# A change to a kernel

A Trainium2 kernel in raw Bass. Each change is traced through the code before it is run; then its result is given, and at the end why.

## The inputs

From the reference program:

~~~python
kernel_name = 'mk_seq_postln_d1_jaxref_r8_d150b4'
~~~

The reference program's inputs, by name, type and shape:

~~~text
L0_attn_x: float32 [16, 512, 128]
L0_attn_gamma: float32 [128]
L0_attn_w_q: float32 [128, 128]
L0_attn_w_kv: float32 [128, 256]
L0_attn_w_out: float32 [128, 128]
L0_ffn_w1_w: float32 [512, 128]
L0_ffn_w1_s: float32 [512]
L0_ffn_w2_w: float32 [512, 128]
L0_ffn_w2_s: float32 [512]
L0_ffn_h1_w: float32 [512, 512]
L0_ffn_h1_s: float32 [512]
L0_ffn_h2_w: float32 [512, 512]
L0_ffn_h2_s: float32 [512]
L0_ffn_w3_w: float32 [128, 512]
L0_ffn_w3_s: float32 [128]
~~~

## The kernel

This version passes the check below. Parts that the changes do not touch are left out, as marked.

~~~python
from contextlib import ExitStack
import concourse.bass as bass
from concourse import mybir
F32 = mybir.dt.float32
F32R = mybir.dt.float32r
ALU = mybir.AluOpType
ACT = mybir.ActivationFunctionType
AX = mybir.AxisListType
P = 128
H, DH = 8, 16
MAIN, PROD8, ONE, LIN = 128, 128, 136, 137
FEAT, DUP, HEAD = 153, 153, 160
SIG, DEN = 16, 17
VS = DH + 1
KV = P + H * VS
REST = FEAT - MAIN
LN_EPS, DEN_EPS, NORM_EPS = 1e-5, 1e-5, 1e-12
FRONT, MIDDLE, FFN, TAIL = range(4)
RING = (
    ("stateT", MIDDLE, 0), ("restT", MIDDLE, 1), ("xT", FRONT, 2), ("acc0", MIDDLE, 0), ("acc1", MIDDLE, 1),
    ("kv0", FRONT, 3), ("kv1", FRONT, 2), ("kv2", FRONT, 3), ("kv3", FRONT, 2), ("qT", FRONT, 0), ("out", MIDDLE, 1),
    ("sq0", FRONT, 2), ("sq1", FRONT, 1), ("rest0", FRONT, 3), ("sq2", FRONT, 0), ("sq3", FRONT, 2), ("sq4", FRONT, 1),
    ("rest1", FRONT, 3), ("sq5", FRONT, 0), ("sq6", FRONT, 2), ("state", FRONT, 1), ("sq7", FRONT, 3))
FPS = (
    ("a0", FFN, 0), ("b0", FFN, 1), ("a1", FFN, 2), ("b1", FFN, 3), ("a2", FFN, 0), ("b2", FFN, 1), ("a3", FFN, 2),
    ("b3", FFN, 3), ("yT", TAIL, 0), ("two0", FFN, 1), ("two1", FFN, 2), ("two2", FFN, 3), ("two3", FFN, 0),
    ("three0", FFN, 1), ("three1", FFN, 3), ("three2", FFN, 2), ("x1T", MIDDLE, 0), ("three3", FFN, 1), ("y", FFN, 3))
def is_positive(count):
    return not isinstance(count, int) or count > 0
def bank_of(table, what):
    return next(b for w, _, b in table if w == what)
def writes_before(table, batches, t, what, bank=None):
    if not isinstance(t, int):
        full = max(stage for _, stage, _ in table)
        per_step = sum(bank in (None, b) for _, _, b in table)
        return per_step * (t - full) + writes_before(table, batches, full, what, bank)
    at = [w for w, _, _ in table].index(what)
    return sum(bank in (None, b) and (step < t or n < at) and 0 <= step - stage < batches
               for step in range(t + 1) for n, (_, stage, b) in enumerate(table))
def build(nc, x, w_q, w_kv, w_out, w1t, w2t, h1t, h2t, w3t, scales, consts, sel_d, out):
    B, N, D = x.shape
    HID = w1t.shape[1]
    NT = N // P
    KT = HID // P
    assert D == P and H * DH == P and NT == 4 and KT == 4 and B % 2 == 0
    x_d = x.rearrange("b (p j) d -> b p j d", j=NT)
    out_d = out.rearrange("b (p j) d -> b p j d", j=NT)
    with ExitStack() as ctx:
        def sb(name, shape, dt=F32):
            return ctx.enter_context(nc.sbuf_tensor(name, shape, dt))
        def sem(name):
            return ctx.enter_context(nc.semaphore(name))
        ring = ctx.enter_context(nc.psum_tensor("ring", [P, 4, 512], F32))
        fps = ctx.enter_context(nc.psum_tensor("fps", [P, 4, 512], F32))
# ... lines 55 to 61 left out
        ident = const[:, 0:P]
# ... lines 63 to 74 left out
        WN = oh2 + KT * HID
        LOADS = (3, 1, 1)
        w_parts = ((0, oh1), (oh1, oh2), (oh2, WN))
        w_hi = sb("w_hi", [P, WN], F32R)
        w_raw = sb("w_raw", [P, WN])
        x_b = [sb(f"x_b{p}", [P, NT, D]) for p in range(2)]
        sq = sb("sq", [P, NT, D])
        ss = sb("ss", [P, NT])
        ssc = sb("ssc", [P, NT])
        rn = sb("rn", [P, NT])
        xn = sb("xn", [P, NT, D])
        xnT_hi = sb("xnT_hi", [P, N], F32R)
        xnT_lo = sb("xnT_lo", [P, N], F32R)
        v_one = sb("v_one", [P, NT, H, 2 * DH])
        phi_k = sb("phi_k", [P, NT, H, HEAD])
        k_half = sb("k_half", [P, 2, H])
        k_mid = sb("k_mid", [P, 2, H, DH])
        qT = [sb(f"qT{g}", [P, N], F32R) for g in range(2)]
        phiT = sb("phiT", [P, H, N])
# ... lines 94 to 122 left out
        lo_sum = sb("lo_sum", [1, 1])
        consts_loaded, scales_loaded, sel_loaded = sem("consts_loaded"), sem("scales_loaded"), sem("sel_loaded")
        sel_ready = sem("sel_ready")
        qkv_w_loaded, w_out_loaded = sem("qkv_w_loaded"), sem("w_out_loaded")
        ffn_w_loaded = [sem(f"ffn_w_loaded{n}") for n in range(3)]
        x_loaded = [sem(f"x_loaded{p}") for p in range(2)]
        stored = sem("stored")
        consts_set = sem("consts_set")
        qkv_w_ready = sem("qkv_w_ready")
        w_hi_ready = [sem(f"w_hi_ready{part}") for part in range(3)]
        lo_sums_ready, lo_sums_added, lo_sum_ready = (sem(n) for n in ("lo_sums_ready", "lo_sums_added", "lo_sum_ready"))
        sq_ready, ss_ready, ssc_ready, rn_ready, xn_ready = (
            sem(n) for n in ("sq_ready", "ss_ready", "ssc_ready", "rn_ready", "xn_ready"))
        x_hi_ready, q_hi_ready, q_lo_ready = sem("x_hi_ready"), sem("q_hi_ready"), sem("q_lo_ready")
        ring_full = sem("ring_full")
        ring_free = [sem(f"ring_free{b}") for b in range(4)]
        phi_k_ready, k_half_ready, k_mid_ready, k_small_ready = (
            sem(n) for n in ("phi_k_ready", "k_half_ready", "k_mid_ready", "k_small_ready"))
        st_rest_ready, sum_copied = sem("st_rest_ready"), sem("sum_copied")
# ... lines 142 to 153 left out
        def peeled(step, t):
            step(t, t % 2, *(0 <= t - stage < B for stage in range(4)))
        def steps_from_2(eng, step):
            peeled(step, 2)
            with eng.Fori(0, B // 2 - 2) as r:
                for half in range(2):
                    step(2 * r + 3 + half, (1 + half) % 2, True, True, True, True)
            for t in range(B - 1, B + 3):
                peeled(step, t)
        def written(table, t, what):
            return writes_before(table, B, t, what) + 1
        def read(table, t, what):
            return writes_before(table, B, t, what, bank_of(table, what)) + 1
        def is_step(t, n):
            return isinstance(t, int) and t == n
        def round_weights(eng, ops, part):
            a, b = w_parts[part]
            eng.wait_ge(ffn_w_loaded[part], 16 * LOADS[part])
            for c in range(a, b, N):
                op = ops.tensor_copy(w_hi[:, c:c + N], w_raw[:, c:c + N])
            op.then_inc(w_hi_ready[part], 1)
        def products(eng, j):
            base = phi_k[:, j, :, LIN:LIN + DH]
            part, (hs, hn), (es, en) = base.ap[0], base.ap[1], base.ap[2]
            fixed = bass.AP(base.tensor, base.offset, [part, [hs, hn], [0, 7], [es, en]])
            moved = bass.AP(base.tensor, base.offset + es, [part, [hs, hn], [1, 7], [es, en]])
            out = phi_k[:, j, :, DH:MAIN].rearrange("p h (s e) -> p h s e", e=DH)
            return eng.tensor_tensor(out, fixed, moved, ALU.mult)
        @block.sync
        def _(sp):
            sp.dma_start(x_b[0][:, :, :], x_d[0]).then_inc(x_loaded[0], 16)
            sp.dma_start(w_qkv_raw[:, 0:2 * P], w_kv).then_inc(qkv_w_loaded, 16)
            sp.dma_start(w_qkv_raw[:, 2 * P:], w_q).then_inc(qkv_w_loaded, 16)
            def load_ffn_weights(part, *weights):
                for o, w in weights:
                    k, n = w.shape[0] // P, w.shape[1]
                    sp.dma_start(w_raw[:, o:o + k * n].rearrange("p (k n) -> p k n", k=k),
                                 w.rearrange("(k p) n -> p k n", p=P)).then_inc(ffn_w_loaded[part], 16)
            def step(t, par, front, middle, ffn, tail):
                if front and not is_step(t, B - 1):
                    if middle:
                        sp.wait_ge(ring_free[bank_of(RING, "out")], read(RING, t, "out"))
                    sp.dma_start(x_b[1 - par][:, :, :],
                                 x_d[bass.ds(t + 1, 1)].rearrange("b p j d -> (b p) j d")
                                 ).then_inc(x_loaded[1 - par], 16)
                if tail:
                    sp.wait_ge(out_ready, t - 2)
                    sp.dma_start(out_d[bass.ds(t - 3, 1)].rearrange("b p j d -> (b p) j d"), o_b[:, :, :])\
                        .then_inc(stored, 16)
            load_ffn_weights(0, (o1, w1t), (o2, w2t), (o3, w3t))
            sp.dma_start(sel_raw[:, :], sel_d).then_inc(sel_loaded, 16)
            peeled(step, 0)
            load_ffn_weights(1, (oh1, h1t))
            load_ffn_weights(2, (oh2, h2t))
            sp.dma_start(w_o[:, :], w_out).then_inc(w_out_loaded, 16)
            peeled(step, 1)
            steps_from_2(sp, step)
            sp.wait_ge(stored, 16 * B)
        @block.tensor
        def _(pe):
            def bank_wait(table, free, t, what):
                before = read(table, t, what) - 1
                if is_positive(before):
                    pe.wait_ge(free[bank_of(table, what)], before)
            def transpose_x(t):
                pe.wait_ge(xn_ready, t + 1)
                bank_wait(RING, ring_free, t, "xT")
                for j in range(NT):
                    mm = nc.tensor.transpose(ring[:, bank_of(RING, "xT"), j * P:(j + 1) * P], xn[:, j, :], ident)
                mm.then_inc(ring_full, 1)
                if is_step(t, 0):
                    keep_busy(256)
                    keep_busy(256)
            def project_kv(t, j):
                if j == 0:
                    pe.wait_ge(ring_free[bank_of(RING, "xT")], read(RING, t, "xT"))
                    if is_step(t, 0):
                        pe.wait_ge(qkv_w_ready, 7)
                bank_wait(RING, ring_free, t, f"kv{j}")
                for n, (x_part, w_part) in enumerate(((xnT_hi, w_qkv_hi), (xnT_hi, w_qkv_lo), (xnT_lo, w_qkv_hi))):
                    mm = nc.tensor.matmul(ring[:, bank_of(RING, f"kv{j}"), 0:KV], x_part[:, j * P:(j + 1) * P],
                                          w_part[:, 0:KV], start=(n == 0), stop=(n == 2))
                mm.then_inc(ring_full, 1)
            def project_q(t):
                bank_wait(RING, ring_free, t, "qT")
                for n, (x_part, w_part) in enumerate(((xnT_hi, w_qkv_hi), (xnT_hi, w_qkv_lo), (xnT_lo, w_qkv_hi))):
                    mm = nc.tensor.matmul(ring[:, bank_of(RING, "qT"), :], w_part[:, KV:], x_part[:, :],
                                          start=(n == 0), stop=(n == 2))
                mm.then_inc(ring_full, 1)
            def wait_q_lo(t, g):
                if g == 0:
                    pe.wait_ge(q_lo_ready, t + 1)
                else:
                    pe.wait_ge(ring_free[bank_of(RING, "qT")], read(RING, t, "qT"))
            def sums_of_q(t, f):
                g, l = f // 4, f % 4
# ... lines 250 to 256 left out
            def rest_of_q(t, g):
                wait_q_lo(t, g)
                bank_wait(RING, ring_free, t, f"rest{g}")
                nc.tensor.matmul(ring[:, bank_of(RING, f"rest{g}"), :], sel[:, 4 * P:5 * P], qT[g][:, :],
                                 start=True, stop=True).then_inc(ring_full, 1)
            def state(t):
                bank = bank_of(RING, "state")
                bank_wait(RING, ring_free, t, "state")
                for g in range(2):
                    for j in range(NT):
# ... lines 267 to 269 left out
                        for hh in range(4):
                            mm = nc.tensor.matmul(ring[32 * hh:32 * hh + 32, bank, g * FEAT:(g + 1) * FEAT],
                                                  v_one[:, j, 4 * g + hh, :], phi_k[:, j, 4 * g + hh, 0:FEAT],
                                                  start=(j == 0 and g == 0), stop=(j == NT - 1),
                                                  skip_group_check=True)
                mm.then_inc(ring_full, 1)
            def transpose_state(t):
                pe.wait_ge(ring_free[bank_of(RING, "state")], read(RING, t - 1, "state"))
                bank_wait(RING, ring_free, t, "stateT")
                for g in range(2):
                    mm = nc.tensor.transpose(ring[:, bank_of(RING, "stateT"), g * P:(g + 1) * P],
                                             st[:, g, 0:MAIN], ident)
                mm.then_inc(ring_full, 1)
            def transpose_rest(t):
                pe.wait_ge(st_rest_ready, t)
                bank_wait(RING, ring_free, t, "restT")
                nc.tensor.transpose(ring[:, bank_of(RING, "restT"), 0:P],
                                    st_rest[:, :, :, :].rearrange("p g j f -> p (g j f)"), ident).then_inc(ring_full, 1)
            def apply_main(t):
                pe.wait_ge(ring_free[bank_of(RING, "stateT")], read(RING, t, "stateT"))
                for g in range(2):
                    bank_wait(RING, ring_free, t, f"acc{g}")
                for g in range(2):
                    for hh in range(4):
                        f = 4 * (hh // 2) + 2 * g + hh % 2
                        if (g, hh) == (1, 3):
                            pe.wait_ge(ring_free[bank_of(RING, "restT")], read(RING, t, "restT"))
                        nc.tensor.matmul(ring[32 * hh:32 * hh + 32, bank_of(RING, f"acc{g}"), :],
                                         w_main[:, g * P + 32 * hh:g * P + 32 * hh + 32], phiT[:, f, :],
                                         start=True, stop=False)
            def apply_rest(t):
                for g in range(2):
                    rows = slice(64 * g, 64 * g + 64)
                    for q in range(2):
                        heads = slice(64 * q, 64 * q + 64)
                        mm = nc.tensor.matmul(ring[heads, bank_of(RING, f"acc{g}"), :], w_rest[rows, heads],
                                              restq[q][rows, :], start=False, stop=True)
                    mm.then_inc(ring_full, 1)
            def project_out(t):
                pe.wait_ge(att_ready, t)
                bank_wait(RING, ring_free, t, "out")
                for j in range(NT):
                    mm = nc.tensor.matmul(ring[:, bank_of(RING, "out"), j * P:(j + 1) * P],
# ... lines 313 to 328 left out
            def layer1(t, m, in_full):
                for what, o in ((f"a{m}", o1), (f"b{m}", o2)):
                    bank_wait(FPS, f_free, t, what)
                    if what == "a0":
                        pe.wait_ge(f_free[bank_of(FPS, "x1T")], read(FPS, t - 1, "x1T"))
                    product(bank_of(FPS, what), o + m * P, x1T[0][:, :], x1T[1][:, :], True, True, in_full)\
                        .then_inc(f_full, 1)
# ... lines 336 to 350 left out
            def layer2(t, m, tiles, in_full):
                hidden(t, f"two{m}", oh1, HID, 0, None, m, tiles, in_full)
            def layer3(t, m, tiles, in_full):
                hidden(t, f"three{m}", oh2, HID, 1, "two", m, tiles, in_full)
            def layer4(t, tiles, in_full):
                hidden(t, "y", o3, D, 0, "three", 0, tiles, in_full)
# ... lines 357 to 363 left out
            def steps_with(in_full):
                def step(t, par, front, middle, ffn, tail):
# ... lines 366 to 378 left out
                        sums_of_q(1, 6)
                        state(1)
                        sums_of_q(1, 7)
                    if middle:
                        transpose_state(t)
                        transpose_rest(t)
                    if front:
                        transpose_x(t)
                    if ffn:
                        layer1(t, 2, in_full)
                        layer1(t, 3, in_full)
                    if middle:
                        apply_main(t)
                        apply_rest(t)
# ... lines 393 to 458 left out
                return step
            def keep_busy(columns):
                ones = v_one[:, :, :, :].rearrange("p j h e -> p (j h e)")
                nc.tensor.matmul(fps[:, 0, 0:columns], ones[:, 0:P], ones[:, 0:columns], start=True, stop=True)
            pe.wait_ge(consts_set, 1)
            for columns in (512, 512, 512, 256):
                keep_busy(columns)
            pe.wait_ge(consts_loaded, 16)
            def second_step():
                transpose_state(1)
                transpose_rest(1)
                transpose_x(1)
                apply_main(1)
                apply_rest(1)
                for j in range(NT):
                    project_kv(1, j)
                project_q(1)
                pe.wait_ge(w_out_loaded, 16)
                project_out(1)
                sums_of_q(1, 0)
                sums_of_q(1, 1)
                rest_of_q(1, 0)
                pe.wait_ge(lo_sums_ready, 3)
                nc.tensor.matmul(fps[0:1, 3, 0:3], half_c, lo_sums[:, :], start=True, stop=True)\
                    .then_inc(lo_sums_added, 1)
                sums_of_q(1, 2)
# ... lines 485 to 495 left out
        def _(act):
            def square(t, par):
                act.wait_ge(x_loaded[par], 8 * (t + 2 - par))
                if is_positive(t):
                    act.wait_ge(ss_ready, t)
                nc.scalar.activation(sq[:, :, :], x_b[par][:, :, :], ACT.Square).then_inc(sq_ready, 1)
            def ring_copy(t, what, out, in_, scale=1.0, last=True):
                act.wait_ge(ring_full, written(RING, t, what))
                op = nc.scalar.activation(out, in_, ACT.Copy, scale=scale)
                if last:
                    op.then_inc(ring_free[bank_of(RING, what)], 1)
            def x_hi(t):
                act.wait_ge(ring_full, written(RING, t, "xT"))
                nc.scalar.activation(xnT_hi[:, :], ring[:, bank_of(RING, "xT"), :], ACT.Copy).then_inc(x_hi_ready, 1)
            def copy_kv(t, j):
                bank = ring[:, bank_of(RING, f"kv{j}"), :]
                k = bank[:, 0:P].rearrange("p (h e) -> p h e", e=DH)
                v = bank[:, P:KV].rearrange("p (h e) -> p h e", e=VS)
                ring_copy(t, f"kv{j}", phi_k[:, j, :, LIN:LIN + DH], k, last=False)
                ring_copy(t, f"kv{j}", phi_k[:, j, :, DUP:HEAD], k[:, :, 0:HEAD - DUP], last=False)
                ring_copy(t, f"kv{j}", v_one[:, j, :, 0:VS], v)
            def copy_q(t):
                act.wait_ge(ring_full, written(RING, t, "qT"))
                bank = ring[:, bank_of(RING, "qT"), :]
                nc.scalar.activation(qT[0][0:64, :], bank[0:64, :], ACT.Copy).then_inc(q_hi_ready, 1)
                nc.scalar.activation(qT[1][64:P, :], bank[64:P, :], ACT.Copy).then_inc(q_hi_ready, 1)
            def square_sums(t, *tiles):
                for f in tiles:
                    act.wait_ge(ring_full, written(RING, t, f"sq{f}"))
                    bank = bank_of(RING, f"sq{f}")
                    nc.scalar.activation(phiT[:, f, :], ring[:, bank, :], ACT.Square).then_inc(ring_free[bank], 1)
            def square_rest(t, g):
                bank = bank_of(RING, f"rest{g}")
                act.wait_ge(ring_full, written(RING, t, f"rest{g}"))
                nc.scalar.activation(restq[g][:, :], ring[:, bank, :], ACT.Square, bias=shift_c)\
                    .then_inc(ring_free[bank], 1)
            def x1_hi(t):
                act.wait_ge(f_full, written(FPS, t, "x1T"))
                nc.scalar.activation(x1T[0][:, :], fps[:, bank_of(FPS, "x1T"), :], ACT.Copy).then_inc(x1hi_ready, 1)
# ... lines 535 to 543 left out
            def state_copy(t):
                ring_copy(t, "state", st[:, :, :].rearrange("p g f -> p (g f)"),
                          ring[:, bank_of(RING, "state"), 0:2 * FEAT])
            def load_table(function, source=half_c):
                nc.scalar.activation(table_use[:, :], source, function)
# ... lines 549 to 554 left out
            def gate_hi(t, m):
                act.wait_ge(f_free[bank_of(FPS, f"b{m}")], read(FPS, t, f"b{m}"))
                nc.scalar.activation(hid[0][0][:, m, :], h32[:, m, :], ACT.Copy).then_inc(hi_ready, 1)
            def gelu(t, layer, m):
                what = f"{('two', 'three')[layer]}{m}"
                act.wait_ge(f_full, written(FPS, t, what))
                scale = (hs1_c, hs2_c)[layer][:, m:m + 1]
                bank = bank_of(FPS, what)
                nc.scalar.activation(hid[1 - layer][0][:, m, :], fps[:, bank, :], ACT.Gelu, scale=scale)\
                    .then_inc(gelu_hi_ready, 1)
                nc.scalar.activation(fps[:, bank, :], fps[:, bank, :], ACT.Gelu, scale=scale)\
                    .then_inc(gelu_ready, 1)
            def copy_y(t):
                act.wait_ge(f_full, written(FPS, t, "y"))
                nc.scalar.activation(yT[:, :], fps[:, bank_of(FPS, "y"), :], ACT.Copy, scale=s3_c)\
                    .then_inc(f_free[bank_of(FPS, "y")], 1)
            def step(t, par, front, middle, ffn, tail):
# ... lines 572 to 584 left out
                    square_sums(t - 1, 7)
                if ffn and not is_step(t, 2):
                    silu(t, 1)
                if middle:
                    ring_copy(t, "stateT", w_main[:, :], ring[:, bank_of(RING, "stateT"), 0:2 * P], half_c)
                    ring_copy(t, "restT", w_rest[:, :], ring[:, bank_of(RING, "restT"), 0:P])
                if front:
                    x_hi(t)
                if is_step(t, 0):
                    act.wait_ge(sel_loaded, 16)
                    nc.scalar.activation(sel[:, :], sel_raw[:, :], ACT.Copy).then_inc(sel_ready, 1)
                if is_step(t, 1):
                    weights_low_bits(1, 0)
                if ffn:
                    gate_hi(t, 0)
                    silu(t, 2)
# ... lines 601 to 632 left out
                    square_rest(t, 0)
                    square_sums(t, 2)
                if is_step(t, 1):
                    x1_hi(t)
                if ffn:
                    gelu(t, 1, 1)
                if front and not is_step(t, B - 1):
                    square(t + 1, 1 - par)
                if front and not is_step(t, 1):
                    square_sums(t, 3)
                if ffn:
                    gelu(t, 1, 2)
                if middle and not is_step(t, 1):
# ... lines 646 to 655 left out
                if middle:
                    load_table(ACT.Silu)
            act.dma_start(col[:, :], scales).then_inc(scales_loaded, 16)
            act.dma_start(const[:, :], consts).then_inc(consts_loaded, 16)
            act.wait_ge(consts_set, 1)
            load_table(ACT.Square, v_one[:, 0, 0, 0:1])
            square(0, 0)
            act.wait_ge(consts_loaded, 16)
            peeled(step, 0)
            peeled(step, 1)
            act.wait_ge(scales_loaded, 16)
            steps_from_2(act, step)
        @block.vector
        def _(dve):
            def sum_squares(t):
                dve.wait_ge(sq_ready, t + 1)
                nc.vector.tensor_reduce(ss[:, :], sq[:, :, :], AX.X, ALU.add).then_inc(ss_ready, 1)
                dve.wait_ge(ss_ready, t + 1)
                if is_positive(t):
                    dve.wait_ge(rn_ready, t)
                nc.vector.tensor_scalar(ssc[:, :], ss[:, :], NORM_EPS ** 2, 1.0 / D, ALU.max, ALU.mult)\
                    .then_inc(ssc_ready, 1)
            def phi_k_main(t, j):
                dve.wait_ge(ring_free[bank_of(RING, f"kv{j}")], read(RING, t, f"kv{j}"))
                products(nc.vector, j).then_inc(phi_k_ready, 1)
            def x_lo(t):
                bank = bank_of(RING, "xT")
                dve.wait_ge(x_hi_ready, t + 1)
                nc.vector.tensor_tensor(xnT_lo[:, :], ring[:, bank, :], xnT_hi[:, :].bitcast(F32), ALU.subtract)\
                    .then_inc(ring_free[bank], 1)
            def q_lo(t):
                bank = bank_of(RING, "qT")
                dve.wait_ge(q_hi_ready, 2 * t + 1)
                nc.vector.tensor_tensor(qT[0][64:P, :], ring[0:64, bank, :], qT[0][0:64, :].bitcast(F32), ALU.subtract)\
                    .then_inc(q_lo_ready, 1)
                dve.wait_ge(q_hi_ready, 2 * t + 2)
                nc.vector.tensor_tensor(qT[1][0:64, :], ring[64:P, bank, :], qT[1][64:P, :].bitcast(F32),
                                        ALU.subtract).then_inc(ring_free[bank], 1)
            def normalise(t):
                for g in range(2):
                    bank = bank_of(RING, f"acc{g}")
                    dve.wait_ge(ring_full, written(RING, t, f"acc{g}"))
                    nc.vector.transpose(num_tok[:, g * N:(g + 1) * N], ring[:, bank, :]).then_inc(ring_free[bank], 1)
                num = num_tok.rearrange("p (g b e) -> p g b e", g=2, e=32)
                for g in range(2):
                    dve.wait_ge(ring_free[bank_of(RING, f"acc{g}")], read(RING, t, f"acc{g}"))
                nc.vector.tensor_scalar(den[:, :, :], num[:, :, :, DEN], DEN_EPS, None, ALU.max).then_inc(den_ready, 1)
                dve.wait_ge(den_ready, t)
                nc.vector.reciprocal(rden[:, :, :], den[:, :, :]).then_inc(rden_ready, 1)
                dve.wait_ge(rden_ready, t)
                nc.vector.tensor_tensor(att_tok.rearrange("p (b g e) -> p g b e", g=2, e=DH), num[:, :, :, 0:DH],
                                        rden[:, :, :].unsqueeze(3).to_broadcast([P, 2, N // 32, DH]), ALU.mult)\
                    .then_inc(att_tok_ready, 1)
                dve.wait_ge(att_tok_ready, t)
                nc.vector.transpose(att[:, :], att_tok).then_inc(att_ready, 1)
# ... lines 711 to 754 left out
            def gate_mult(t, m):
                a, b = f"a{m}", f"b{m}"
                dve.wait_ge(f_full, written(FPS, t, b))
                dve.wait_ge(f_free[bank_of(FPS, a)], read(FPS, t, a))
                nc.vector.scalar_tensor_tensor(out=h32[:, m, :], in0=fps[:, bank_of(FPS, b), :],
                                               scalar=s2_c[:, m:m + 1], in1=gate[:, m % 2, :], op0=ALU.mult,
                                               op1=ALU.mult).then_inc(f_free[bank_of(FPS, b)], 1)
            def gate_lo(t, m):
                dve.wait_ge(hi_ready, KT * (t - 2) + m + 1)
                nc.vector.tensor_tensor(hid[0][1][:, m, :], h32[:, m, :], hid[0][0][:, m, :].bitcast(F32),
                                        ALU.subtract).then_inc(split_ready, 1)
            def gelu_tile(t, layer, m):
                bank = bank_of(FPS, f"{('two', 'three')[layer]}{m}")
                hi, lo = hid[1 - layer][0][:, m, :], hid[1 - layer][1][:, m, :]
                dve.wait_ge(gelu_ready, 2 * KT * (t - 2) + KT * layer + m + 1)
                nc.vector.tensor_tensor(lo, fps[:, bank, :], hi.bitcast(F32), ALU.subtract)\
                    .then_inc(f_free[bank], 1)
            def step(t, par, front, middle, ffn, tail):
                if ffn:
                    gate_mult(t, 0)
                    gate_mult(t, 1)
                if front:
                    x_lo(t)
                if ffn:
                    gate_lo(t, 0)
                    gate_mult(t, 2)
                    gate_lo(t, 1)
                    gate_mult(t, 3)
                    gate_lo(t, 2)
                    gate_lo(t, 3)
                if middle:
                    normalise(t)
                if tail:
                    sum_z(t, 1 - par)
                if ffn:
                    gelu_tile(t, 0, 0)
                if front:
                    phi_k_main(t, 0)
                if ffn:
                    gelu_tile(t, 0, 1)
                if front:
                    q_lo(t)
                if ffn:
                    gelu_tile(t, 0, 2)
                if middle:
                    sum_x1(t, 1 - par)
                if ffn:
                    gelu_tile(t, 0, 3)
                if front:
                    phi_k_main(t, 1)
                if ffn:
                    gelu_tile(t, 1, 0)
                if middle:
                    norm_scale(t - 1, x1p, mv, rstd, mv_ready, rstd_ready, x1[1 - par], x1_ready)
                if front:
                    phi_k_main(t, 2)
                if ffn:
                    gelu_tile(t, 1, 1)
                if front:
                    phi_k_main(t, 3)
                if ffn:
                    gelu_tile(t, 1, 2)
                if middle:
                    x1_lo(t)
                if front and not is_step(t, B - 1):
                    sum_squares(t + 1)
                if ffn:
                    gelu_tile(t, 1, 3)
                if tail:
                    if is_positive(t - 3):
                        dve.wait_ge(stored, 16 * (t - 3))
                    norm_scale(t - 3, z, zmv, zrstd, zmv_ready, zrstd_ready, o_b, out_ready)
            def square_sums(t, f):
                bank = bank_of(RING, f"sq{f}")
                dve.wait_ge(ring_full, written(RING, t, f"sq{f}"))
                nc.vector.tensor_copy(phiT[:, f, :], ring[:, bank, :]).then_inc(sum_copied, 1)
                dve.wait_ge(sum_copied, 1)
                nc.vector.tensor_tensor(phiT[:, f, :], phiT[:, f, :], ring[:, bank, :], ALU.mult)\
                    .then_inc(ring_free[bank], 1)
            def first_step():
                x_lo(0)
                phi_k_main(0, 0)
                phi_k_main(0, 1)
                q_lo(0)
                phi_k_main(0, 2)
                phi_k_main(0, 3)
                sum_squares(1)
                square_sums(0, 6)
            def second_step():
                round_weights(dve, nc.vector, 0)
                round_weights(dve, nc.vector, 1)
                x_lo(1)
                round_weights(dve, nc.vector, 2)
                normalise(1)
                phi_k_main(1, 0)
                sum_x1(1, 0)
                q_lo(1)
                norm_scale(0, x1p, mv, rstd, mv_ready, rstd_ready, x1[0], x1_ready)
                dve.wait_ge(lo_sums_added, 1)
                nc.vector.tensor_reduce(lo_sum[:, :], fps[0:1, 3, 0:3], AX.X, ALU.add).then_inc(lo_sum_ready, 1)
                phi_k_main(1, 1)
                x1_lo(1)
                phi_k_main(1, 2)
                phi_k_main(1, 3)
                sum_squares(2)
# ... lines 860 to 862 left out
            w_v = w_qkv[:, P:KV].rearrange("p (h e) -> p h e", e=VS)
            nc.vector.tensor_scalar(w_qkv[:, 0:P], w_qkv_raw[:, 0:P], gam_c, None, ALU.mult).then_inc(qkv_w_ready, 1)
            nc.vector.tensor_scalar(w_v[:, :, 0:DH], w_qkv_raw[:, P:2 * P].rearrange("p (h e) -> p h e", e=DH), gam_c,
                                    None, ALU.mult).then_inc(qkv_w_ready, 1)
            nc.vector.tensor_scalar(w_qkv[:, KV:], w_qkv_raw[:, 2 * P:], gam_c, DH ** -0.5, ALU.mult, ALU.mult)\
                .then_inc(qkv_w_ready, 1)
# ... lines 869 to 871 left out
            dve.wait_ge(qkv_w_ready, 4)
            nc.vector.tensor_scalar(w_v[:, :, SIG], w_sum[:, :], 0.5, None, ALU.mult).then_inc(qkv_w_ready, 1)
            dve.wait_ge(qkv_w_ready, 5)
            nc.vector.tensor_copy(w_qkv_hi[:, :], w_qkv[:, :]).then_inc(qkv_w_ready, 1)
            dve.wait_ge(qkv_w_ready, 6)
            nc.vector.tensor_tensor(w_qkv_lo[:, :], w_qkv[:, :], w_qkv_hi[:, :].bitcast(F32), ALU.subtract)\
                .then_inc(qkv_w_ready, 1)
            first_step()
            second_step()
            steps_from_2(dve, step)
        @block.gpsimd
        def _(pool):
            def normed_x(t, par):
                pool.wait_ge(ssc_ready, t + 1)
                nc.gpsimd.tensor_tensor(rn[:, :], ssc[:, :], neg_half, ALU.pow).then_inc(rn_ready, 1)
                pool.wait_ge(rn_ready, t + 1)
                if is_positive(t):
                    pool.wait_ge(ring_full, written(RING, t - 1, "xT"))
                nc.gpsimd.tensor_tensor(xn[:, :, :], x_b[par][:, :, :],
                                        rn[:, :].unsqueeze(2).to_broadcast([P, NT, D]), ALU.mult)\
                    .then_inc(xn_ready, 1)
            def k_small(t, pair):
                j0 = 2 * pair
                for j in (j0, j0 + 1):
                    pool.wait_ge(ring_free[bank_of(RING, f"kv{j}")], read(RING, t, f"kv{j}"))
                if is_positive(2 * t + pair):
                    pool.wait_ge(k_small_ready, 2 * t + pair)
                k = phi_k[:, j0:j0 + 2, :, LIN:LIN + DH]
                half_sum, ones = (v_one[:, j0:j0 + 2, :, n] for n in (SIG, DEN))
                nc.gpsimd.tensor_tensor(k_half[:, :, :], half_sum, neg_half[:, 0:2].unsqueeze(2).to_broadcast([P, 2, H]),
                                        ALU.subtract).then_inc(k_half_ready, 1)
                nc.gpsimd.tensor_tensor(phi_k[:, j0:j0 + 2, :, ONE], ones, half_sum, ALU.subtract)
                pool.wait_ge(k_half_ready, 2 * t + pair + 1)
                nc.gpsimd.tensor_tensor(k_mid[:, :, :, :], k, k_half[:, :, :].unsqueeze(3).to_broadcast([P, 2, H, DH]),
                                        ALU.subtract).then_inc(k_mid_ready, 1)
                nc.gpsimd.tensor_tensor(phi_k[:, j0:j0 + 2, :, PROD8:PROD8 + 8], k[:, :, :, 0:8], k[:, :, :, 8:16],
                                        ALU.mult)
                pool.wait_ge(k_mid_ready, 2 * t + pair + 1)
                nc.gpsimd.tensor_tensor(phi_k[:, j0:j0 + 2, :, 0:DH], k, k_mid[:, :, :, :], ALU.mult)\
                    .then_inc(k_small_ready, 1)
            def spread_rest(t):
                pool.wait_ge(ring_free[bank_of(RING, "state")], read(RING, t - 1, "state"))
                nc.gpsimd.tensor_tensor(st_rest[:, :, :, 0:REST],
                                        st[:, :, MAIN:FEAT].unsqueeze(2).to_broadcast([P, 2, 2, REST]),
                                        mask_rest.unsqueeze(1).to_broadcast([P, 2, 2, REST]), ALU.mult)\
                    .then_inc(st_rest_ready, 1)
            def inv_std(n, var_ready, var, rs, rs_ready):
                pool.wait_ge(var_ready, n + 1)
                nc.gpsimd.tensor_tensor(rs[:, :], var[:, :], neg_half[:, :], ALU.pow).then_inc(rs_ready, 1)
            def step(t, par, front, middle, ffn, tail):
                if middle:
                    spread_rest(t)
                if front:
                    k_small(t, 0)
                if tail:
                    inv_std(t - 3, zveps_ready, zveps, zrstd, zrstd_ready)
                if front:
                    k_small(t, 1)
                if middle:
                    inv_std(t - 1, veps_ready, veps, rstd, rstd_ready)
                if front and not is_step(t, B - 1):
                    normed_x(t + 1, 1 - par)
            nc.gpsimd.memset(v_one[:, :, :, :], 1.0)
            nc.gpsimd.memset(st_rest[:, :, :, :], 0.0).then_inc(consts_set, 1)
            pool.wait_ge(consts_loaded, 16)
            normed_x(0, 0)
            peeled(step, 0)
            spread_rest(1)
            k_small(1, 0)
            k_small(1, 1)
            inv_std(0, veps_ready, veps, rstd, rstd_ready)
            normed_x(2, 0)
            steps_from_2(pool, step)
def kernel(**inputs):
    import numpy as _np
    import concourse.bacc as _bacc
    from concourse import mybir as _mybir
    from concourse.bass_utils import run_bass_kernel_spmd as _run
    a = {k: _np.ascontiguousarray(v) for k, v in inputs.items()}
    data = {
        "x": a["L0_attn_x"], "w_q": a["L0_attn_w_q"], "w_kv": a["L0_attn_w_kv"], "w_out": a["L0_attn_w_out"],
    }
    by_half = data["w_q"].reshape(128, 2, 2, 2, DH).transpose(0, 2, 1, 3, 4)
    data["w_q"] = _np.ascontiguousarray(by_half.reshape(128, 128))
    data["w_out"] = _np.ascontiguousarray(data["w_out"].reshape(2, 4, DH, 128).transpose(1, 0, 2, 3).reshape(128, 128))
    for name in ("w1", "w2", "h1", "h2", "w3"):
        data[name] = _np.ascontiguousarray(a[f"L0_ffn_{name}_w"].T)
    columns = [a["L0_attn_gamma"]] + [a[f"L0_ffn_{name}_s"] for name in ("w3", "w1", "w2", "h1", "h2")]
    data["scales"] = _np.concatenate([c.reshape(-1, 128).T for c in columns], axis=1)
    row, f = _np.arange(128)[:, None], _np.arange(128)[None, :]
    rest = _np.arange(REST)[None, :]
    scale = _np.where(rest == ONE - MAIN, 1.0, 0.5)
    part = f % 32
    is_one, is_lin = part == ONE - MAIN, (part >= LIN - MAIN) & (part < REST)
    data["consts"] = _np.concatenate([
        _np.eye(128), *((row // 32 % 2 == j) * scale for j in range(2)), _np.full((128, 4), -0.5),
        _np.where(row < DH, 1.0, 0.5), (is_one | is_lin).T,
    ], axis=1).astype(_np.float32)
    of_head, e = row % 64 // DH, row % DH
    pairs = (e == f % DH) | (e == (f + f // DH) % DH)
    sums = [(of_head == hh) & pairs for hh in range(4)]
    eighth = (part < 8) & (e % 8 == part)
    sums.append((of_head == f // 32) & (eighth | is_lin & (e == part - (LIN - MAIN))))
    data["sel"] = _np.concatenate(sums, axis=1).astype(_np.float32)
    nc = _bacc.Bacc("TRN2", target_bir_lowering=False, num_devices=1)
    arrays, args = {}, []
    for name, arr in data.items():
        arrays[f"in_{name}"] = arr
        args.append(nc.dram_tensor(f"in_{name}", arr.shape, _mybir.dt.from_np(arr.dtype), kind="ExternalInput").ap())
    args.append(nc.dram_tensor("out_0", data["x"].shape, _mybir.dt.float32, kind="ExternalOutput").ap())
    build(nc, *args)
    r = _run(nc, [arrays], core_ids=[0])
    return r.results[0]["out_0"]
~~~

## The check

Each version is built for the chip and then run in the instruction-level simulator with its race detector on. The run must end, and the outputs must be finite and agree with the reference within bounds. A version can fail by a data race, a semaphore race, a deadlock, NaN or inf, wrong values, a read of memory that it has not written, or a refusal by the build. The simulator fills memory that was never written with NaN and refuses most reads of bytes that still belong to an earlier tile.

## Change 1, to the kernel above

~~~diff
--- before.py
+++ after.py
@@ -17,7 +17,7 @@
 LN_EPS, DEN_EPS, NORM_EPS = 1e-5, 1e-5, 1e-12
 FRONT, MIDDLE, FFN, TAIL = range(4)
 RING = (
-    ("stateT", MIDDLE, 0), ("restT", MIDDLE, 1), ("xT", FRONT, 2), ("acc0", MIDDLE, 0), ("acc1", MIDDLE, 1),
+    ("stateT", MIDDLE, 0), ("restT", MIDDLE, 1), ("acc0", MIDDLE, 0), ("acc1", MIDDLE, 1),
     ("kv0", FRONT, 3), ("kv1", FRONT, 2), ("kv2", FRONT, 3), ("kv3", FRONT, 2), ("qT", FRONT, 0), ("out", MIDDLE, 1),
     ("sq0", FRONT, 2), ("sq1", FRONT, 1), ("rest0", FRONT, 3), ("sq2", FRONT, 0), ("sq3", FRONT, 2), ("sq4", FRONT, 1),
     ("rest1", FRONT, 3), ("sq5", FRONT, 0), ("sq6", FRONT, 2), ("state", FRONT, 1), ("sq7", FRONT, 3))
@@ -37,7 +37,8 @@
     at = [w for w, _, _ in table].index(what)
     return sum(bank in (None, b) and (step < t or n < at) and 0 <= step - stage < batches
                for step in range(t + 1) for n, (_, stage, b) in enumerate(table))
-def build(nc, x, w_q, w_kv, w_out, w1t, w2t, h1t, h2t, w3t, scales, consts, sel_d, out):
+X0T = 2
+def build(nc, x, xT, w_q, w_kv, w_out, w1t, w2t, h1t, h2t, w3t, scales, consts, sel_d, rn_rows, out):
     B, N, D = x.shape
     HID = w1t.shape[1]
     NT = N // P
@@ -45,6 +46,8 @@
     assert D == P and H * DH == P and NT == 4 and KT == 4 and B % 2 == 0
     x_d = x.rearrange("b (p j) d -> b p j d", j=NT)
     out_d = out.rearrange("b (p j) d -> b p j d", j=NT)
+    rn_d = [bass.AP(rn_rows.tensor, rn_rows.offset + j * P, [[1, P], [1, 1]]) for j in range(NT)]
+    rn_all = bass.AP(rn_rows.tensor, rn_rows.offset, [[0, P], [1, N]])
     with ExitStack() as ctx:
         def sb(name, shape, dt=F32):
             return ctx.enter_context(nc.sbuf_tensor(name, shape, dt))
@@ -82,6 +85,9 @@
         ss = sb("ss", [P, NT])
         ssc = sb("ssc", [P, NT])
         rn = sb("rn", [P, NT])
+        rn_row = sb("rn_row", [P, N])
+        x_cols = sb("x_cols", [P, N])
+        x_scaled = sb("x_scaled", [P, N])
         xn = sb("xn", [P, NT, D])
         xnT_hi = sb("xnT_hi", [P, N], F32R)
         xnT_lo = sb("xnT_lo", [P, N], F32R)
@@ -126,6 +132,8 @@
         qkv_w_loaded, w_out_loaded = sem("qkv_w_loaded"), sem("w_out_loaded")
         ffn_w_loaded = [sem(f"ffn_w_loaded{n}") for n in range(3)]
         x_loaded = [sem(f"x_loaded{p}") for p in range(2)]
+        cols_loaded, rn_stored, rn_row_loaded = sem("cols_loaded"), sem("rn_stored"), sem("rn_row_loaded")
+        x0T_full, x_scaled_ready, x_lo_ready = sem("x0T_full"), sem("x_scaled_ready"), sem("x_lo_ready")
         stored = sem("stored")
         consts_set = sem("consts_set")
         qkv_w_ready = sem("qkv_w_ready")
@@ -189,6 +197,12 @@
                     k, n = w.shape[0] // P, w.shape[1]
                     sp.dma_start(w_raw[:, o:o + k * n].rearrange("p (k n) -> p k n", k=k),
                                  w.rearrange("(k p) n -> p k n", p=P)).then_inc(ffn_w_loaded[part], 16)
+            def spread_norms(n):
+                sp.wait_ge(rn_ready, n + 1)
+                for j in range(NT):
+                    sp.dma_start(rn_d[j], rn[:, j:j + 1]).then_inc(rn_stored, 16)
+                sp.wait_ge(rn_stored, 16 * NT * n)
+                sp.dma_start(rn_row[:, :], rn_all).then_inc(rn_row_loaded, 16)
             def step(t, par, front, middle, ffn, tail):
                 if front and not is_step(t, B - 1):
                     if middle:
@@ -196,14 +210,21 @@
                     sp.dma_start(x_b[1 - par][:, :, :],
                                  x_d[bass.ds(t + 1, 1)].rearrange("b p j d -> (b p) j d")
                                  ).then_inc(x_loaded[1 - par], 16)
+                    if is_positive(t):
+                        sp.wait_ge(x_scaled_ready, t)
+                    sp.dma_start(x_cols[:, :], xT[bass.ds(t + 1, 1)].rearrange("b d n -> (b d) n"))\
+                        .then_inc(cols_loaded, 16)
+                    spread_norms(t + 1)
                 if tail:
                     sp.wait_ge(out_ready, t - 2)
                     sp.dma_start(out_d[bass.ds(t - 3, 1)].rearrange("b p j d -> (b p) j d"), o_b[:, :, :])\
                         .then_inc(stored, 16)
             load_ffn_weights(0, (o1, w1t), (o2, w2t), (o3, w3t))
             sp.dma_start(sel_raw[:, :], sel_d).then_inc(sel_loaded, 16)
-            peeled(step, 0)
+            sp.dma_start(x_b[1][:, :, :], x_d[1]).then_inc(x_loaded[1], 16)
+            sp.dma_start(x_cols[:, :], xT[1]).then_inc(cols_loaded, 16)
             load_ffn_weights(1, (oh1, h1t))
+            spread_norms(1)
             load_ffn_weights(2, (oh2, h2t))
             sp.dma_start(w_o[:, :], w_out).then_inc(w_out_loaded, 16)
             peeled(step, 1)
@@ -215,18 +236,16 @@
                 before = read(table, t, what) - 1
                 if is_positive(before):
                     pe.wait_ge(free[bank_of(table, what)], before)
-            def transpose_x(t):
-                pe.wait_ge(xn_ready, t + 1)
-                bank_wait(RING, ring_free, t, "xT")
+            def transpose_x0():
+                pe.wait_ge(xn_ready, 1)
                 for j in range(NT):
-                    mm = nc.tensor.transpose(ring[:, bank_of(RING, "xT"), j * P:(j + 1) * P], xn[:, j, :], ident)
-                mm.then_inc(ring_full, 1)
-                if is_step(t, 0):
-                    keep_busy(256)
-                    keep_busy(256)
+                    mm = nc.tensor.transpose(ring[:, X0T, j * P:(j + 1) * P], xn[:, j, :], ident)
+                mm.then_inc(x0T_full, 1)
+                keep_busy(256)
+                keep_busy(256)
             def project_kv(t, j):
                 if j == 0:
-                    pe.wait_ge(ring_free[bank_of(RING, "xT")], read(RING, t, "xT"))
+                    pe.wait_ge(x_lo_ready, t + 1)
                     if is_step(t, 0):
                         pe.wait_ge(qkv_w_ready, 7)
                 bank_wait(RING, ring_free, t, f"kv{j}")
@@ -287,6 +306,8 @@
                                     st_rest[:, :, :, :].rearrange("p g j f -> p (g j f)"), ident).then_inc(ring_full, 1)
             def apply_main(t):
                 pe.wait_ge(ring_free[bank_of(RING, "stateT")], read(RING, t, "stateT"))
+                if is_step(t, 1):
+                    pe.wait_ge(ring_free[bank_of(RING, "sq6")], read(RING, 0, "sq6"))
                 for g in range(2):
                     bank_wait(RING, ring_free, t, f"acc{g}")
                 for g in range(2):
@@ -382,8 +403,8 @@
                     if middle:
                         transpose_state(t)
                         transpose_rest(t)
-                    if front:
-                        transpose_x(t)
+                    if is_step(t, 0):
+                        transpose_x0()
                     if ffn:
                         layer1(t, 2, in_full)
                         layer1(t, 3, in_full)
@@ -467,7 +488,6 @@
             def second_step():
                 transpose_state(1)
                 transpose_rest(1)
-                transpose_x(1)
                 apply_main(1)
                 apply_rest(1)
                 for j in range(NT):
@@ -504,9 +524,9 @@
                 op = nc.scalar.activation(out, in_, ACT.Copy, scale=scale)
                 if last:
                     op.then_inc(ring_free[bank_of(RING, what)], 1)
-            def x_hi(t):
-                act.wait_ge(ring_full, written(RING, t, "xT"))
-                nc.scalar.activation(xnT_hi[:, :], ring[:, bank_of(RING, "xT"), :], ACT.Copy).then_inc(x_hi_ready, 1)
+            def x0_hi():
+                act.wait_ge(x0T_full, 1)
+                nc.scalar.activation(xnT_hi[:, :], ring[:, X0T, :], ACT.Copy).then_inc(x_hi_ready, 1)
             def copy_kv(t, j):
                 bank = ring[:, bank_of(RING, f"kv{j}"), :]
                 k = bank[:, 0:P].rearrange("p (h e) -> p h e", e=DH)
@@ -588,9 +608,9 @@
                 if middle:
                     ring_copy(t, "stateT", w_main[:, :], ring[:, bank_of(RING, "stateT"), 0:2 * P], half_c)
                     ring_copy(t, "restT", w_rest[:, :], ring[:, bank_of(RING, "restT"), 0:P])
-                if front:
-                    x_hi(t)
                 if is_step(t, 0):
+                    x0_hi()
+                    square(1, 1)
                     act.wait_ge(sel_loaded, 16)
                     nc.scalar.activation(sel[:, :], sel_raw[:, :], ACT.Copy).then_inc(sel_ready, 1)
                 if is_step(t, 1):
@@ -636,7 +656,7 @@
                     x1_hi(t)
                 if ffn:
                     gelu(t, 1, 1)
-                if front and not is_step(t, B - 1):
+                if front and not is_step(t, 0) and not is_step(t, B - 1):
                     square(t + 1, 1 - par)
                 if front and not is_step(t, 1):
                     square_sums(t, 3)
@@ -678,11 +698,10 @@
             def phi_k_main(t, j):
                 dve.wait_ge(ring_free[bank_of(RING, f"kv{j}")], read(RING, t, f"kv{j}"))
                 products(nc.vector, j).then_inc(phi_k_ready, 1)
-            def x_lo(t):
-                bank = bank_of(RING, "xT")
-                dve.wait_ge(x_hi_ready, t + 1)
-                nc.vector.tensor_tensor(xnT_lo[:, :], ring[:, bank, :], xnT_hi[:, :].bitcast(F32), ALU.subtract)\
-                    .then_inc(ring_free[bank], 1)
+            def x0_lo():
+                dve.wait_ge(x_hi_ready, 1)
+                nc.vector.tensor_tensor(xnT_lo[:, :], ring[:, X0T, :], xnT_hi[:, :].bitcast(F32), ALU.subtract)\
+                    .then_inc(x_lo_ready, 1)
             def q_lo(t):
                 bank = bank_of(RING, "qT")
                 dve.wait_ge(q_hi_ready, 2 * t + 1)
@@ -773,8 +792,6 @@
                 if ffn:
                     gate_mult(t, 0)
                     gate_mult(t, 1)
-                if front:
-                    x_lo(t)
                 if ffn:
                     gate_lo(t, 0)
                     gate_mult(t, 2)
@@ -832,18 +849,17 @@
                 nc.vector.tensor_tensor(phiT[:, f, :], phiT[:, f, :], ring[:, bank, :], ALU.mult)\
                     .then_inc(ring_free[bank], 1)
             def first_step():
-                x_lo(0)
+                x0_lo()
+                sum_squares(1)
                 phi_k_main(0, 0)
                 phi_k_main(0, 1)
                 q_lo(0)
                 phi_k_main(0, 2)
                 phi_k_main(0, 3)
-                sum_squares(1)
                 square_sums(0, 6)
             def second_step():
                 round_weights(dve, nc.vector, 0)
                 round_weights(dve, nc.vector, 1)
-                x_lo(1)
                 round_weights(dve, nc.vector, 2)
                 normalise(1)
                 phi_k_main(1, 0)
@@ -881,15 +897,26 @@
             steps_from_2(dve, step)
         @block.gpsimd
         def _(pool):
-            def normed_x(t, par):
+            def norm_of_x(t):
                 pool.wait_ge(ssc_ready, t + 1)
+                if is_positive(t - 1):
+                    pool.wait_ge(rn_stored, 16 * NT * (t - 1))
                 nc.gpsimd.tensor_tensor(rn[:, :], ssc[:, :], neg_half, ALU.pow).then_inc(rn_ready, 1)
-                pool.wait_ge(rn_ready, t + 1)
-                if is_positive(t):
-                    pool.wait_ge(ring_full, written(RING, t - 1, "xT"))
-                nc.gpsimd.tensor_tensor(xn[:, :, :], x_b[par][:, :, :],
+            def normed_x0():
+                pool.wait_ge(rn_ready, 1)
+                nc.gpsimd.tensor_tensor(xn[:, :, :], x_b[0][:, :, :],
                                         rn[:, :].unsqueeze(2).to_broadcast([P, NT, D]), ALU.mult)\
                     .then_inc(xn_ready, 1)
+            def normed_cols(t):
+                pool.wait_ge(cols_loaded, 16 * t)
+                pool.wait_ge(rn_row_loaded, 16 * t)
+                pool.wait_ge(ring_full, written(RING, t - 1, "qT"))
+                nc.gpsimd.tensor_tensor(xnT_hi[:, :], x_cols[:, :], rn_row[:, :], ALU.mult).then_inc(x_hi_ready, 1)
+                nc.gpsimd.tensor_tensor(x_scaled[:, :], x_cols[:, :], rn_row[:, :], ALU.mult).then_inc(x_scaled_ready, 1)
+                pool.wait_ge(x_scaled_ready, t)
+                pool.wait_ge(x_hi_ready, t + 1)
+                nc.gpsimd.tensor_tensor(xnT_lo[:, :], x_scaled[:, :], xnT_hi[:, :].bitcast(F32), ALU.subtract)\
+                    .then_inc(x_lo_ready, 1)
             def k_small(t, pair):
                 j0 = 2 * pair
                 for j in (j0, j0 + 1):
@@ -921,26 +948,32 @@
             def step(t, par, front, middle, ffn, tail):
                 if middle:
                     spread_rest(t)
+                if front and not is_step(t, 0):
+                    normed_cols(t)
                 if front:
                     k_small(t, 0)
+                if is_step(t, 0):
+                    norm_of_x(1)
                 if tail:
                     inv_std(t - 3, zveps_ready, zveps, zrstd, zrstd_ready)
                 if front:
                     k_small(t, 1)
                 if middle:
                     inv_std(t - 1, veps_ready, veps, rstd, rstd_ready)
-                if front and not is_step(t, B - 1):
-                    normed_x(t + 1, 1 - par)
+                if front and not is_step(t, 0) and not is_step(t, B - 1):
+                    norm_of_x(t + 1)
             nc.gpsimd.memset(v_one[:, :, :, :], 1.0)
             nc.gpsimd.memset(st_rest[:, :, :, :], 0.0).then_inc(consts_set, 1)
             pool.wait_ge(consts_loaded, 16)
-            normed_x(0, 0)
+            norm_of_x(0)
+            normed_x0()
             peeled(step, 0)
+            normed_cols(1)
             spread_rest(1)
             k_small(1, 0)
             k_small(1, 1)
             inv_std(0, veps_ready, veps, rstd, rstd_ready)
-            normed_x(2, 0)
+            norm_of_x(2)
             steps_from_2(pool, step)
 def kernel(**inputs):
     import numpy as _np
@@ -949,8 +982,10 @@
     from concourse.bass_utils import run_bass_kernel_spmd as _run
     a = {k: _np.ascontiguousarray(v) for k, v in inputs.items()}
     data = {
-        "x": a["L0_attn_x"], "w_q": a["L0_attn_w_q"], "w_kv": a["L0_attn_w_kv"], "w_out": a["L0_attn_w_out"],
+        "x": a["L0_attn_x"], "xT": None, "w_q": a["L0_attn_w_q"], "w_kv": a["L0_attn_w_kv"], "w_out": a["L0_attn_w_out"],
     }
+    by_tile = data["x"].reshape(-1, 128, 4, 128).transpose(0, 3, 2, 1)
+    data["xT"] = _np.ascontiguousarray(by_tile.reshape(-1, 128, 512))
     by_half = data["w_q"].reshape(128, 2, 2, 2, DH).transpose(0, 2, 1, 3, 4)
     data["w_q"] = _np.ascontiguousarray(by_half.reshape(128, 128))
     data["w_out"] = _np.ascontiguousarray(data["w_out"].reshape(2, 4, DH, 128).transpose(1, 0, 2, 3).reshape(128, 128))
@@ -978,6 +1013,7 @@
     for name, arr in data.items():
         arrays[f"in_{name}"] = arr
         args.append(nc.dram_tensor(f"in_{name}", arr.shape, _mybir.dt.from_np(arr.dtype), kind="ExternalInput").ap())
+    args.append(nc.dram_tensor("rn_rows", [512], _mybir.dt.float32).ap())
     args.append(nc.dram_tensor("out_0", data["x"].shape, _mybir.dt.float32, kind="ExternalOutput").ap())
     build(nc, *args)
     r = _run(nc, [arrays], core_ids=[0])
~~~

### Trace

1. Hunks, in order.
- `RING` loses `("xT", FRONT, 2)`, so `ring_full` and bank 2 counts shrink by one per front step.
- `X0T = 2`. `build` gains `xT` and `rn_rows`.
- `rn_d` and `rn_all` are access patterns on DRAM.
- New SBUF `rn_row`, `x_cols`, `x_scaled`, 2048 bytes each. Six new semaphores.
- SP: `spread_norms`; `peeled(step, 0)` is replaced by explicit loads of batch 1; `step` gains a column load and `spread_norms(t + 1)`.
- PE: `transpose_x0` only; `project_kv` waits on `x_lo_ready`; `apply_main` gains a step 1 wait.
- ACT: `x0_hi`, with `square(1, 1)` moved earlier.
- DVE: `x0_lo`, with `sum_squares(1)` moved earlier.
- Pool: `norm_of_x`, `normed_x0`, `normed_cols`.
- Host: `xT` and the internal `rn_rows` tensor.

2. Layout. The host takes x as (b, p, j, d) and transposes to (b, d, j, p), so column j*128+p holds token (p, j). `rn_d[j]` starts at offset 128j and steps 1 over 128 partitions, so rn[p, j] lands at 128j+p. `rn_all` has step 0 over partitions and 512 contiguous values. The old transpose wrote `j * P:(j + 1) * P` with column p, the same order. Dictionary order x, xT, w_q, w_kv, w_out, five FFN weights, scales, consts, sel matches the signature; the `None` under `"xT"` is replaced before the loop and keeps its place.

3. Table counts. Bank 2 in step 0 is now kv1, kv3, sq0, sq3, sq6, giving `ring_free[2]` = 5. `transpose_x0` increments `x0T_full`, not `ring_full`, so the first `ring_full` value is kv0's. `written(RING, 0, "kv0")` = 1. In step 1 the order stateT, restT, acc0, acc1, kv0 matches `second_step`. The hidden lines of `step` could name "xT", but the printed lines name it nowhere any more.

4. Bank 2 in step 0. Is kv1 able to overwrite the transposed x before it is read? `bank_wait` for kv1 has before = 0 and emits no wait. But `project_kv(0, 0)` waits `x_lo_ready` >= 1, raised by `x0_lo`, which waited `x_hi_ready` >= 1 from `x0_hi`. Both readers have finished. The two read in turn, so ACT and DVE do not meet in the bank.

5. Waits removed with `transpose_x(1)`. It waited for all of bank 2's step 0 frees, including DVE's `square_sums(0, 6)`, which writes `phiT[:, 6, :]`. `apply_main(1)` reads f = 6. The new wait is `read(RING, 0, "sq6")` = 5, exactly that last increment. f = 7 is squared by ACT before its stateT copy, and PE waits on that copy. From step 2, tile 6 is not printed on DVE; ACT's line for it is left out, and on ACT it would precede stateT's copy. `kv1`'s own `bank_wait` still guards bank 2.

6. xnT buffers. `normed_cols(t)` waits `ring_full` >= `written(RING, t - 1, "qT")`. At t=1 that is kv0 to kv3 then qT, value 5; PE finishes matmuls in program order, so every read of `xnT_hi` and `xnT_lo` for batch 0 is complete. For symbolic t = 2r+3 the formula is 21(t-2) plus the step 1 count, which agrees with step 0 having the 16 FRONT entries and later steps 21. Last use t = B-1 uses the integer branch with t-1 = B-2. RAW is covered: `x_scaled_ready` >= t and `x_hi_ready` >= t+1 (ACT gives 1, batch 1 gives 2). `x_lo_ready` is 1 from DVE, then 2 from Pool, and Pool cannot reach it before PE consumed the first.

7. `x_cols` and `rn_row` reuse. Batch 1 loads need no guard. SP step 1 waits `x_scaled_ready` >= 1 before loading columns of batch 2, and `spread_norms(2)` comes behind the same wait. The first multiply also reads both buffers but carries only `x_hi_ready`. Could it still be reading? It precedes the x_scaled multiply on Pool, and each Q7 core starts an instruction only when it has finished its share of the previous one, while completion needs all eight cores. So the second's completion covers the first.

8. DRAM `rn_rows`. Four stores of 16 give 64 per batch; the load waits `16 * NT * n`: 64 at n=1, 128 at n=2. It is the full total, so partial completions cannot satisfy it. Can stores of batch 2 overwrite rows being loaded for batch 1? Pool waits `rn_row_loaded` >= 16 before raising `x_scaled_ready` to 1, which SP has waited for. In a middle step t=5, SP waits 5, which implies load 5 landed. Closed.

9. `rn` itself. Batch 1's write needs `normed_x0`'s read finished: Pool has passed `k_small(0, 0)`, which waits for kv copies that derive from `xn_ready`. Batch 2's write waits `rn_stored` >= 64, batch 3's 128. SP reads only after `rn_ready` >= n+1. `ssc` is rewritten after `rn_ready` >= t, as before.

10. Deadlock at the start. SP waits `rn_ready` >= 2 before loading part 2 and w_out. Pool gives it after `k_small(0, 0)`, needing kv0 and kv1, needing `qkv_w_ready` 7, whose weights SP issued first, and x_lo. It also needs `ssc_ready` 2: DVE `sum_squares(1)` from ACT `square(1, 1)`, which waits `x_loaded[1]` >= 8*(1+2-1) = 16, issued before the blocking wait. ACT's `sel_loaded` is issued earlier too. DVE's wait for part 2 is in `second_step`, after `sum_squares(1)`. ACT's left-out step 0 lines could name weights, and cannot be judged.

11. Steady state. SP step t waits for out(t), loads x, waits for `normed_cols(t)`, then for `norm_of_x(t+1)` at the end of Pool step t. That needs `sum_squares(t+1)`, from ACT's square, fed by the x load already issued. The store of t-3 comes after; DVE's `norm_scale(t - 3)` needs `stored` 16(t-3), the stores of previous SP steps. Pool step t+1 needs loads SP issued in step t. No cycle. At t = B-1 SP and Pool both skip the next batch, and `normed_cols(B-1)` has 16(B-1) on both load semaphores.

12. `x_b[0]` is reloaded in SP step 1 after out(1) is read, which follows `normed_x0` through PE. `sq` is guarded by `ss_ready`, 1 at `square(1, 1)`. `sum_squares(0)` must sit in left-out DVE lines; they are unchanged.

13. Legality. Pool touches only SBUF here: `x_cols`, `rn_row`, `x_scaled`, `xnT_hi`, `xnT_lo`. Pool now writes F32R outputs with mult and subtract; DVE already does subtract into F32R. The Trainium skill does not say whether Pool rounds likewise; if hi were rounded differently, lo still takes the difference. DMAs keep one dtype, no cast; 4-byte runs are slow but legal, and the repeated address is a source, which is allowed.

14. Space. Growth is 6144 bytes per partition. Printed buffers give about 101 KiB, but many allocations are left out, so a total cannot be formed. This stays an open risk.

15. Weighing. No printed line leaves an access unordered or a wait unmet. The riskiest new access is the round trip of `rn` through `rn_rows`, closed by `sp.wait_ge(rn_stored, 16 * NT * n)` for the read and `sp.wait_ge(x_scaled_ready, t)` for the overwrite. Residual risk is SBUF space and F32R on Pool. The forecast is a pass.

Verdict before the run: it passes the check (chance of passing: 76 in 100).

### Result

The version passed the check. It also gave the right result on a Trainium2 chip.

## Why change 1 passed

A near version failed with a data race:

~~~text
RaceCondition: Single-core race (core 0)
READ(phiT) without proper synchronization with prior op WRITE(phiT) which is DVE instruction #20, but this READ is only synchronized with DVE instructions through #18.
Prior Instruction I-4449 : DVE TensorTensor wait:S[sum_copied]>=1 out=[dt.float32@phiT_set+3072:[[4096, 128], [1, 512]]] in=[dt.float32@phiT_set+3072:[[4096, 128], [1, 512]], dt.float32@ring_set+1024:[[2048, 128], [1, 512]]] op=AluOpType.mult  update:S[ring_free2]++1
[cut]
~~~

From that version to this one:

~~~diff
--- before.py
+++ after.py
@@ -307,4 +307,6 @@
             def apply_main(t):
                 pe.wait_ge(ring_free[bank_of(RING, "stateT")], read(RING, t, "stateT"))
+                if is_step(t, 1):
+                    pe.wait_ge(ring_free[bank_of(RING, "sq6")], read(RING, 0, "sq6"))
                 for g in range(2):
                     bank_wait(RING, ring_free, t, f"acc{g}")
@@ -909,8 +911,8 @@
                 pool.wait_ge(cols_loaded, 16 * t)
                 pool.wait_ge(rn_row_loaded, 16 * t)
+                pool.wait_ge(ring_full, written(RING, t - 1, "qT"))
+                nc.gpsimd.tensor_tensor(xnT_hi[:, :], x_cols[:, :], rn_row[:, :], ALU.mult).then_inc(x_hi_ready, 1)
                 nc.gpsimd.tensor_tensor(x_scaled[:, :], x_cols[:, :], rn_row[:, :], ALU.mult).then_inc(x_scaled_ready, 1)
                 pool.wait_ge(x_scaled_ready, t)
-                pool.wait_ge(ring_full, written(RING, t - 1, "qT"))
-                nc.gpsimd.tensor_copy(xnT_hi[:, :], x_scaled[:, :]).then_inc(x_hi_ready, 1)
                 pool.wait_ge(x_hi_ready, t + 1)
                 nc.gpsimd.tensor_tensor(xnT_lo[:, :], x_scaled[:, :], xnT_hi[:, :].bitcast(F32), ALU.subtract)\
~~~

The change could most easily have broken at `phiT[:, 6, :]` in step 1. DVE writes that tile in `square_sums(0, 6)`, and `apply_main(1)` reads it, since g=1, hh=2 gives f=6. In the kernel before the change, `transpose_x(1)` stood ahead of `apply_main(1)`. Its `bank_wait` on "xT" demanded all 6 step 0 frees of bank 2, the last being DVE's multiply for sq6. Removing that transpose removed the wait. The waits left ahead of `apply_main(1)`'s matmuls in `second_step` are on banks 0 and 1 and on `st_rest_ready`, which Pool raises after a wait on bank 1; kv1's wait on bank 2 comes later.

The added `pe.wait_ge(ring_free[bank_of(RING, "sq6")], read(RING, 0, "sq6"))` restores the order. Bank 2 now has kv1, kv3, sq0, sq3, sq6 in step 0, so the value is 5, which includes that multiply.

The near version lacks this wait. Its message names that DVE multiply: offset 3072 = 6 × 512 in `phiT`, `ring_set+1024` = bank 2, update `ring_free2`. The reader is cut off; likely it is the tile 6 matmul of `apply_main(1)`. The rule comes from the message and the code: a read on another engine needs a wait that covers the writer's completion. The other differing lines, on `xnT_hi`, do not touch `phiT`.

The trace in hindsight. The forecast was right. Step 5 decided it: it listed what left with `transpose_x(1)`, found the tile 6 read and recounted the wait as 5.

In step 14, "Printed buffers give about 101 KiB" matches the buffers printed before the change; with the three new ones it is about 107 KiB. Either figure rests on the left-out weight offsets.

Steps 3, 5, 10 and 12 rested partly on left-out lines: the hidden parts of `step`, ACT's sq6 line, ACT's weight waits and the first `sum_squares(0)`.

The result settles the SBUF space doubt of step 14. The simulator run and the chip run both settle step 13's doubt about Pool writing F32R, as far as the output bounds show.

To carry over. When a step is removed from one engine's queue, list each semaphore wait it carried and find which later instructions of that engine relied on it for other buffers; recount the threshold of any wait put in its place against the shortened table.
